# A change to a kernel

A Trainium2 kernel in Tile. Each change is traced through the code before it is run; then its result is given, and at the end why.

## The inputs

The reference program's inputs, by name, type and shape:

~~~text
L0_attn_x: float32 [4, 2048, 256]
L0_attn_sin: float32 [1369, 16]
L0_attn_cos: float32 [1369, 16]
L0_attn_w_qkv: float32 [256, 768]
L0_attn_b_qkv: float32 [768]
L0_attn_w_proj: float32 [256, 256]
L0_attn_b_proj: float32 [256]
L0_ffn_w_gate: float32 [704, 256]
L0_ffn_w_up: float32 [704, 256]
L0_ffn_w_down: float32 [256, 704]
~~~

## The kernel

This version passes the check below. Parts that the changes do not touch are left out, as marked.

~~~python
import itertools
from contextlib import ExitStack
import numpy as np
import concourse.bass as bass
import concourse.tile as tile
from concourse import mybir
from concourse.masks import make_identity
from concourse._compat import with_exitstack
F32 = mybir.dt.float32
F32R = mybir.dt.float32r
BF16 = mybir.dt.bfloat16
I32 = mybir.dt.int32
AF = mybir.ActivationFunctionType
ALU = mybir.AluOpType
AX = mybir.AxisListType
ET = mybir.EngineType
P = 128
BLK = 16
QW = 512
EPS = 1e-5
EXPO = 0x7F800000
ORDERED = {ET.PE, ET.Activation, ET.DVE, ET.Pool, ET.SP}
LEAD = 5
PITCH_FF = 34000.0
PITCH_QK0 = 20000.0
PITCH_QK1 = 20000.0
PITCH_QK = 34000.0
PITCH_W = 18000.0
NPR = 8
NQK = 2
NFF = 4
LATE = 2500.0
LATE_SUMS = 9000.0
MARGIN = 600.0
MARGIN_FF = 2000.0
MARGIN_LAST = 600.0
MARGIN_QK = 1500.0
MARGIN_G = 1000.0
MARGIN_BANK = 300.0
PATIENCE = 3000.0
AHEAD = 1500.0
ROOM = 600.0
ROOM_LAST = 600.0
ROOM_MOST = 1000.0
V_LATE = 10000.0
NEED_BY = 7
LOADS_LAST = 2
SHARE = 0.6
class Pace:
    def __init__(self):
        self.now = 0.0
        self.spent = {"pe": 0.0, "v": 0.0}
        self.free = {"v": 0.0, "s": 0.0, "g": 0.0, "d": 0.0}
    def on(self, engine, ns, ready=0.0):
        t = max(self.free[engine], self.now, ready) + ns
        self.free[engine] = t
        if engine == "v":
            self.spent["v"] += ns
        return t
    def pe(self, ns):
        self.now += ns
        self.spent["pe"] += ns
    def v(self, n, ready=0.0):
        return self.on("v", n / 0.96 + 66.0, ready)
    def s(self, n, ready=0.0):
        return self.on("s", n / 1.2 + 65.0, ready)
    def g(self, n, ready=0.0):
        return self.on("g", 2.11 * n + 145.0, ready) + MARGIN_G
    def v_first(self, n, ready=0.0):
        v, g = (max(self.free[e], self.now, ready) for e in "vg")
        return v + n / 0.96 + 66.0 <= g + 2.11 * n + 145.0
    def d(self, ready=0.0):
        return self.on("d", 600.0, ready) + 3000.0
class Side:
    def __init__(self, pace):
        self.pace = pace
        self.streams = []
        self.room = {}
    def add(self, gen, first=False, margin=lambda: MARGIN):
        self.streams.insert(0 if first else len(self.streams), [gen, 0.0, first, margin])
    def step(self, e):
        got = next(e[0], True)
        self.streams.remove(e)
        if got is not True:
            e[1] = got[0] if isinstance(got, tuple) else got + e[3]() if got else 0.0
            self.streams.insert(0 if e[2] else len(self.streams), e)
    def call(self, room=ROOM):
        now, spent = self.pace.now, self.pace.spent
        self.room = {k: min(self.room.get(k, 0.0) + room, ROOM_MOST) for k in spent}
        for e in list(self.streams):
            if e[1] <= now and (e[2] or min(self.room.values()) > 0.0):
                before = dict(spent)
                self.step(e)
                for k in spent:
                    self.room[k] -= spent[k] - before[k]
    def drain(self, until=lambda: False):
        while self.streams and not until():
            e = min(self.streams, key=lambda e: e[1])
            self.pace.now = max(self.pace.now, e[1]) + 100.0
            self.step(e)
@with_exitstack
def tile_attn_fp4ffn_postln(
    ctx: ExitStack,
    tc: tile.TileContext,
    x: bass.AP,
    xT: bass.AP,
    tabT: bass.AP,
    w_qk: bass.AP,
    w_first: bass.AP,
    b_first: bass.AP,
    w_v: bass.AP,
    b_qk: bass.AP,
    b_v: bass.AP,
    w_proj: bass.AP,
    b_proj: bass.AP,
    w_gate: bass.AP,
    w_up: bass.AP,
    w_down: bass.AP,
    out: bass.AP,
):
    nc = tc.nc
    B, N, C = x.shape
    DH, _, NR = tabT.shape
    FF = w_gate.shape[0]
    HD = DH // 2
    HP = P // 2
    H = C // DH
    NG = w_qk.shape[1]
    HG = H // NG
    NT = N // P
    NQ = N // QW
    TQ = QW // P
    CC = C // P
    PRE = N - NR
    RB = PRE // QW
    FC = -(-FF // P)
    FH = FF // 2
    WR = 88
    NWR = FF // WR
    SCALE = 1.0 / float(np.sqrt(DH))
    KR = 3 * DH
    KS = KR + 2
    ND = QW
    HQ = QW // 2
    NS = ND + 2 * QW
    DV = DH + 1
    NQP, NKP, NKL, NVP, NVL = 3, 3, 3, 4, 6
    NU = H
    TU = 2 * TQ
    KL = FF - (FC - 1) * P
    assert DH == BLK and 2 * HG * DH == P and NQ == 4 and KS <= HP and 2 * KL == P and FF % WR == 0 and FH <= QW and B > 1
    PS = bass.MemoryType.PSUM
    pace = Pace()
    side = Side(pace)
    const = ctx.enter_context(tc.tile_pool(name="const", bufs=1))
    dram = ctx.enter_context(tc.tile_pool(name="dram", bufs=2, space=bass.MemoryType.DRAM))
    ctx.enter_context(tc.manual_schedule(engines=ORDERED))
    ps_o = ctx.enter_context(tc.tile_pool(name="ps_o", bufs=1, space=PS))
    ps_r = ctx.enter_context(tc.tile_pool(name="ps_r", bufs=6, space=PS))
    ps_f = ctx.enter_context(tc.tile_pool(name="ps_f", bufs=1, space=PS))
    def bank():
        return ps_r.tile([P, QW], F32, tag="bank", name="bank")
    at_item, side_free = [0], [0.0, None]
    def side_bank():
        patience = pace.now + PATIENCE
        while at_item[0] < len(items) and pace.now < side_free[0]:
            if pace.now > patience:
                return bank()
            yield (min(side_free[0], pace.now + 1000.0),)
        if at_item[0] == len(items):
            return bank()
        side_free[:] = 1.0e12, ps_f.tile([P, QW], F32, tag="side", name="side")
        return side_free[1]
    def side_done(pt, t):
        if pt is side_free[1]:
            side_free[:] = t + MARGIN_BANK, None
        return t
    def hold(ins):
        if ins.ins.engine not in ORDERED:
            tc.keep_in_program_order(ins)
    def mm(out, lhsT, rhs, start, stop):
        nc.tensor.matmul(out, lhsT=lhsT, rhs=rhs, start=start, stop=stop)
        n = int(np.prod(rhs.shape[1:]))
        pace.pe(n / 0.6 + 10.0 if rhs.dtype == F32 else n / 2.4 + 12.0)
    def mm3(out, lhsT, rhs):
        n = len(lhsT)
        for k in range(n):
            (ah, al), (bh, bl) = lhsT[k], rhs[k]
            mm(out, ah, bh, k == 0, False)
            mm(out, ah, bl, False, False)
            mm(out, al, bh, False, k == n - 1)
    def mm2(outs, lhsTs, rhss):
        for k, (out, lhsT, rhs) in enumerate(zip(outs, lhsTs, rhss)):
            mul = nc.tensor.matmul(out, lhsT=lhsT, rhs=rhs, start=True, stop=True)
            if k:
                hold(mul)
        pace.pe(int(np.prod(rhss[0].shape[1:])) / 2.4 + 20.0)
    def move(out, in_, ready=0.0):
        hold(nc.sync.dma_start(out=out, in_=in_))
        return pace.d(ready)
    def flip(out, in_, idn):
        nc.tensor.transpose(out, in_, idn)
        pace.pe(165.0)
    wp = [const.tile([P, CC, C], F32R, name=f"wp{k}") for k in range(2)]
    wgu = [const.tile([P, 2, CC, FF], F32R, name=f"wgu{k}") for k in range(2)]
    wd = [const.tile([P, FC, C], F32R, name=f"wd{k}") for k in range(2)]
    bp = const.tile([P, C], F32, name="bp")
    ident = const.tile([P, P], F32, name="ident")
    nhalf = const.tile([P, 1], F32, name="nhalf")
    bvc = const.tile([P, CC], F32, name="bvc")
    qps = [const.tile([P, 2 * QW], F32R, name=f"qp{i}") for i in range(NQP)]
    kps = [const.tile([P, N + ND], F32R, name=f"kp{i}") for i in range(NKP)]
    vps = [const.tile([P, NT, DV], F32, name=f"vp{i}") for i in range(NVP)]
    po = ps_o.tile([P, QW], F32, name="po")
    wk = ctx.enter_context(tc.tile_pool(name="wk", bufs=2))
    pp = ctx.enter_context(tc.tile_pool(name="pp", bufs=NPR))
    rp = ctx.enter_context(tc.tile_pool(name="rp", bufs=1))
    mp = ctx.enter_context(tc.tile_pool(name="mp", bufs=3))
    fw = ctx.enter_context(tc.tile_pool(name="fw", bufs=1))
    early = ExitStack()
    ec = early.enter_context(tc.tile_pool(name="ec", bufs=1))
    ew = early.enter_context(tc.tile_pool(name="ew", bufs=1))
    T0 = RB * QW
    wqk = [ec.tile([P, CC, NG, P], F32R, name=f"wqk{k}") for k in range(2)]
    wv = [ec.tile([P, CC, C], F32R, name=f"wv{k}") for k in range(2)]
    bqk = ec.tile([P, NG + 3], F32, name="bqk")
    tab = ec.tile([P, 2, QW], F32, name="tab")
    sin_sb, cos_sb = tab[:, 0], tab[:, 1]
    vst = ec.tile([P, H, TQ, DV], F32, name="vst")
    def x_part(k):
        return ew.tile([P, CC, QW], F32R, tag=f"x{k}", name=f"x{k}")
    def staging():
        return ec.tile([P, CC, QW], F32, tag="xs", name="xs")
    late = []
    def ff_tile(tag, cols, dtype=F32):
        pool = late[0] if tag.endswith(str(NFF)) else fw
        return pool.tile([P, cols], dtype, tag=tag, name=tag)
    def wide_tile(tag, dtype=F32, cols=FC * P):
        return ff_tile(tag, cols, dtype)
    w_qk_c = w_qk.rearrange("(c p) g m -> p c g m", p=P)
    w1 = fw.tile([P, CC, P], F32, tag="xr0", name="w1")
    w1_rot = fw.tile([P, CC, P], F32, tag="xr1", name="w1_rot")
# ... lines 243 to 245 left out
    tab_1 = {
        RB + k: pool.tile([P, 2, QW], F32, tag=tag, name="tab_1")
# ... lines 248 to 272 left out
    for _ in range(2):
# ... lines 274 to 283 left out
    def fetch_rest():
        wqk_f.append(staging().rearrange("p c (g m) -> p c g m", g=NG))
        loads = [(wqk_f[0], w_qk_c), (bqk[:, :NG], b_qk)]
        loads.append((wp_f, w_proj.rearrange("(c p) f -> p c f", p=P)))
        loads.append((bp, b_proj.partition_broadcast(P)))
        loads.append((bvc, b_v.rearrange("(c p) -> p c", p=P)))
        for out_, in_ in loads:
            move(out_, in_)
    turned = {}
# ... lines 293 to 314 left out
    def halve(parts, src, tt=None):
        if tt is nc.gpsimd:
            tt.tensor_copy(parts[0], src)
        else:
            nc.scalar.copy(parts[0], src)
        (tt or nc.vector).tensor_tensor(parts[1], src, parts[0].bitcast(F32), ALU.subtract)
    def both(n, out, in0, in1, op, ready=0.0, fast=False):
        if fast and pace.v_first(n, ready):
            nc.vector.tensor_tensor(out, in0, in1, op)
            return pace.v(n, ready)
        nc.gpsimd.tensor_tensor(out, in0, in1, op)
        return pace.g(n, ready)
    def quantize(u, src, y, rows, nb, fast=False, again=0, wait=False):
        n = nb * BLK
        def blocks(t):
            return t.rearrange("p (n k) -> p n k", k=BLK)
        def wide(t):
            return t[:rows].rearrange("p (n u) -> p n u", u=1).broadcast_to([rows, nb, BLK])
# ... lines 333 to 347 left out
        def each(out, in0, in1, op, t):
            done = 0.0
            for engine, cost, k0, k1 in parts:
                engine.tensor_tensor(out[:, k0:k1], in0[:, k0:k1], in1[:, k0:k1], op)
                done = max(done, cost((k1 - k0) * BLK, t))
            return done
# ... lines 354 to 369 left out
    def prepare_weights():
# ... lines 371 to 384 left out
        for m, w in enumerate((w_gate, w_up)):
            for r in range(NWR):
                start = pace.now
                nat = fw.tile([P, C], F32, tag=f"xr{u}", name="wn")
# ... lines 389 to 419 left out
    def split_x(src):
        while units or pending_units:
            yield pace.now + 300.0
        xh, xl = x_part(0), x_part(1)
        for c in range(CC):
            halve([xh[:, c, :], xl[:, c, :]], src[c], nc.gpsimd)
            pace.g(QW)
            yield pace.g(QW)
        return xh, xl
    def project_qk(w, b, blk, g, xx):
        tt = nc.gpsimd
        pt = yield from side_bank()
        mm3(pt, [[w[:, c, g, :] for w in wqk] for c in range(CC)], [[t[:, c, :] for t in xx] for c in range(CC)])
        pending_units.pop()
        q = ew.tile([P, QW], F32, tag=f"q{w}", name="q")
        nc.scalar.activation(q, pt, AF.Identity, bias=bqk[:, g : g + 1])
        t = side_done(pt, pace.s(QW))
        if blk >= RB:
            rot = ew.tile([P, QW], F32, tag=f"rot{w}", name="rot")
# ... lines 439 to 450 left out
        if blk * HQ < ND:
            d = ew.tile([P, QW], F32, tag=f"rot{w}", name="d")[:, :HQ]
# ... lines 453 to 455 left out
    def cut_out(w, b, g, q, col):
        n = q.shape[1]
        part = ew.tile([P, 2, QW], F32R, tag=f"part{w}", name="part")[:, :, :n]
# ... lines 459 to 475 left out
    def project_v(b, t, xx):
        pt = yield from side_bank()
        cols = slice(t % TQ * P, (t % TQ + 1) * P)
        mm3(pt[:, :C], [[x[:, c, cols] for x in xx] for c in range(CC)], [[w[:, c, :] for w in wv] for c in range(CC)])
        yield from keep_v(b, t, pt, True)
    def keep_v(b, t, pt, side=False):
        nc.scalar.copy(vst[:, :, t % TQ, 0:DH], pt[:, :C].rearrange("p (h d) -> p h d", h=H))
        t1 = pace.s(C)
        if side:
            side_done(pt, t1)
        if t % TQ == TQ - 1:
            yield t1
            t1 = move(
                vscratch[b][:, :, t + 1 - TQ : t + 1, :].rearrange("h p t d -> p h (t d)"),
                vst.rearrange("p h t d -> p h (t d)"),
            )
        yield t1
    def start_batch(b):
        if b == 0:
            scratch[b] = dram.tile([2, NG, P, N + ND], F32, tag="qk0", name="qk")
        else:
            scratch[b] = dram.tile([2, 2 * H, DH, N + ND], F32, tag="qk", name="qk")
        vscratch[b] = dram.tile([H, P, NT, DV], F32, tag="v", name="v")
    units, pending_units = [], []
    done = {}
    def project_units(w):
        while True:
            while not units:
                yield pace.now + 300.0
            unit = units.pop(0)
            if unit is None:
                return
            pending_units.append(unit)
            yield from project_qk(w, *unit)
            b, blk, g, _ = unit
            done[b, g] = done.get((b, g), 0) + 1
            if done[b, g] == NQ:
                ready.add((b, g))
    def prepare(b, groups, pitch, with_v):
        start = pace.now
        n = 0
        last = None
        for blk in range(NQ):
            yield start + n * pitch
            xs = staging()
            r = LATE + move(xs, xT[b, :, blk * QW : (blk + 1) * QW].rearrange("(c p) n -> p c n", p=P))
            if blk >= RB:
                while last is not None and turned.get(last[0], 0) < last[1]:
                    yield pace.now + 300.0
                yield from fetch_tables(blk)
                last = (b, blk), len(groups) + turned.get((b, blk), 0)
            yield r
            xx = yield from split_x([xs[:, c, :] for c in range(CC)])
            for k, g in enumerate(groups):
                yield start + n * pitch
                while len(units) > 1:
                    yield pace.now + 300.0
                n += 1
                units.append((b, blk, g, xx))
                if with_v:
                    yield from project_v(b, blk * TQ + k, xx)
    def first_qk(blk):
        xs = first_x[blk]
        pt = bank()
        for c in range(CC):
            mm(pt, w1[:, c], xs[c], c == 0, c == CC - 1)
        q = pp.tile([P, QW], F32, tag="pr", name="q")
        if blk < RB:
            nc.scalar.activation(q, pt, AF.Identity, bias=bqk[:, NG : NG + 1])
            t = pace.s(QW)
        else:
            rot = pp.tile([P, QW], F32, tag="pr", name="rot")
            nc.vector.scalar_tensor_tensor(q, pt, bqk[:, NG : NG + 1], tab_1[blk][:, 1], ALU.add, ALU.mult)
            pace.v(QW)
            on = slice(max(PRE - blk * QW, 0), QW)
            pr = bank()
            for c in range(CC):
                mm(pr[:, on], w1_rot[:, c], xs[c][:, on], c == 0, c == CC - 1)
            nc.vector.scalar_tensor_tensor(
                rot[:, on], pr[:, on], bqk[:, NG + 1 : NG + 2], tab_1[blk][:, 0, on], ALU.add, ALU.mult
            )
            t = pace.v(QW)
            yield t
            nc.vector.tensor_tensor(q[:, on], q[:, on], rot[:, on], ALU.add)
            t = pace.v(QW)
        yield t
        cuts = [(q, ND + blk * QW)]
        if blk * HQ < ND:
            d = ew.tile([P, QW], F32, tag=f"rot{blk}", name="d")[:, :HQ]
            nc.gpsimd.tensor_tensor(d, q[:, :HQ], q[:, HQ:], ALU.subtract)
            pace.g(HQ)
            cuts.append((d, blk * HQ))
        for k, (v, col) in enumerate(cuts):
            n = v.shape[1]
            tt, cost = (nc.gpsimd, pace.g) if k or blk < RB else (nc.vector, pace.v)
            if k:
                part = mp.tile([P, QW], F32, tag="more", name="part").bitcast(F32R)
                parts = [part[:, i * HQ : (i + 1) * HQ] for i in range(2)]
            elif blk < 3:
                if blk < 2:
                    part = ew.tile([P, 2, QW], F32R, tag=f"part{blk}", name="part")
                else:
                    part = qps[2].rearrange("p (i n) -> p i n", i=2)
                parts = [part[:, i] for i in range(2)]
            else:
                parts = [wide_tile(f"qy{i}", F32R)[:, :QW] for i in (2, 3)]
            nc.scalar.copy(parts[0], v)
            yield pace.s(n)
            tt.tensor_tensor(parts[1], v, parts[0].bitcast(F32), ALU.subtract)
            yield cost(n)
            seg = col >= NS
            for i in range(2):
                move(
                    first[seg][i, :, :, col - seg * NS : col - seg * NS + n].rearrange("h d n -> (h d) n"),
                    parts[i].bitcast(F32),
                )
    def first_v(blocks, at=0.0):
        yield at
        for t in blocks:
            pt = bank()
            cols = slice(t % TQ * P, (t % TQ + 1) * P)
            for c in range(CC):
                mm(pt[:, :C], first_x[t // TQ][c][:, cols], wv_f[:, c, :], c == 0, c == CC - 1)
            yield from keep_v(0, t, pt)
    def first_rest():
        for c in range(CC):
            halve([w[:, c] for w in wqk], wqk_f[0][:, c], nc.gpsimd)
            pace.g(QW)
            yield pace.g(QW)
        for blk in range(NQ):
            if blk >= RB:
                while blk > RB and turned.get((0, blk - 1), 0) < 1:
                    yield pace.now + 300.0
                yield from fetch_tables(blk)
            xx = yield from split_x(first_x[blk])
            units.append((0, blk, 1, xx))
            while len(units) > 1:
                yield pace.now + 300.0
        while turned.get((0, NQ - 1), 0) < 1:
            yield pace.now + 300.0
        halve(wv, wv_f, nc.gpsimd)
        pace.g(CC * C)
        yield pace.g(CC * C)
        side.add(prepare_weights(), margin=margin_qk)
    items = [(b, h0, f) for b in range(1) for h0 in range(0, H, 2) for f in range(2)]
    items += [(b, h0, f) for b in range(1, B - 1) for f in range(2) for h0 in range(0, H, 2)]
    items = [
        (b, tuple((h0 + s, 2 * f + r) for r in range(2) for s in range(2))) for b, h0, f in items
    ]
    for c in range(NQ):
        items += [(B - 1, tuple((h0 + j, c) for j in range(NQ))) for h0 in range(0, H, NQ)]
    kfree, vfree = list(kps), list(vps)
    shifted = set()
    rows, vals = {}, {}
    def load_item(i):
        b, chunks = items[i]
        moves = []
        def source(s, h, p, n, k, cols):
            at = h // HG * 2 * HG + s * HG + h % HG
            src = scratch[b][p : p + n, at, :, cols]
            return src if n == k else src.broadcast_to([k, DH, cols.stop - cols.start])
        def parts(s):
            return ((0, 2, 0, 2), (2, 1, 0, 1)) if s else ((0, 2, 0, 1), (2, 1, 1, 1))
        def fetch(s, h, cols, t):
            for r, k, p, n in parts(s):
                dst = t[:, : cols.stop - cols.start].bitcast(F32)
                r0 = h % 2 * HP
                if b > 0:
                    yield move(dst[r0 + r * DH : r0 + (r + k) * DH], source(s, h, p, n, k, cols))
                    continue
                for half in range(2):
                    at = half * HP + s * HP // 2 + h % HG * HD
                    src = scratch[b][p : p + n, h // HG, at : at + HD, cols]
                    if n < k:
                        src = src.broadcast_to([k, HD, cols.stop - cols.start])
                    at = r0 + (half * 3 + r) * HD
                    yield move(dst[at : at + k * HD], src)
        def fetch_first(s, h, cols, t, seg):
            c0, c1 = max(cols.start, seg * NS), min(cols.stop, NS if seg == 0 else N + ND)
            for r, k, p, n in parts(s):
                src = first[seg][p : p + n, s * HG + h, :, c0 - seg * NS : c1 - seg * NS]
                if n < k:
                    src = src.broadcast_to([k, DH, c1 - c0])
                r0 = h % 2 * HP
                yield move(
                    t[r0 + r * DH : r0 + (r + k) * DH, c0 - cols.start : c1 - cols.start].bitcast(F32), src
                )
        keys = slice(0, N + ND)
        qp = qps[i % NQP]
        if b < B - 1:
            h0, c = chunks[0]
            heads, cols = (h0, h0 + 1), slice(ND + c * QW, ND + (c + 2) * QW)
            kept = b == 0 and c > 0
            kt = rows[i - 1][1][0] if kept else kfree.pop(0)
            rows[i] = qp, [kt, kt]
            for seg in range(2) if (b, h0 // HG) == (0, 0) else (None,):
                for h in heads:
                    if not kept:
                        moves.append(fetch(1, h, keys, kt) if seg is None else fetch_first(1, h, keys, kt, seg))
                    if seg is None:
                        moves.append(fetch(0, h, cols, qp))
                    elif seg == c // 2:
                        moves.append(fetch_first(0, h, cols, qp, seg))
        else:
            kts = [kfree.pop(0) for _ in range(2)]
            rows[i] = qp, kts
            for j, (h, c) in enumerate(chunks):
                kt = kts[j // 2]
                if j % 2 == 0 and any(kt is t for t in bare):
                    bare.pop(0)
                    for r0 in (KR, HP + KR):
                        move(kt[r0 : r0 + KS - KR, :].bitcast(F32), kps[0][r0 : r0 + KS - KR, :].bitcast(F32))
                moves.append(fetch(1, h, keys, kt))
                moves.append(
                    fetch(
                        0,
                        h,
                        slice(ND + c * QW, ND + (c + 1) * QW),
                        qp[:, j // 2 * QW : (j // 2 + 1) * QW],
                    )
                )
        yield from chain(moves)
    def load_values(i):
        b, chunks = items[i]
        if b == 0 and chunks[0][1]:
            vals[i] = vals[i - 1]
            return
        vs = {}
        for h, c in chunks:
            if h not in vs:
                vs[h] = vfree.pop(0)
                move(vs[h], vscratch[b][h])
        vals[i] = [vs[h] for h, c in chunks]
    def release(tiles, free):
        for t in tiles:
            if not any(t is u for u in free):
                free.append(t)
    def shift(i, mx):
        qp = rows[i][0]
        neg = wk.tile([P, 2, TU], F32, tag="neg", name="neg")
        sp = wk.tile([P, 2, 2, TU], F32, tag="sp", name="sp")
        nc.vector.tensor_reduce(neg, mx, AX.X, ALU.max, negate=True)
        nc.vector.tensor_copy(sp[:, :, 0].bitcast(F32R), neg)
        nc.vector.tensor_tensor(sp[:, :, 1].bitcast(F32R), neg, sp[:, :, 0], ALU.subtract)
        yield pace.v(600) + 1500.0
        pt = bank()[: 4 * TU, :P]
        st = wk.tile([4 * TU, P], F32R, tag="st", name="st")
        flip(pt, sp.rearrange("p h r t -> p (h r t)"), ident)
        nc.scalar.copy(st, pt)
        yield pace.s(P)
        for s in range(2):
            move(
                qp[s * HP + KR : s * HP + KS, :]
                .bitcast(F32)
                .rearrange("r (t p) -> r t p", p=P),
                st[s * 2 * TU : (s + 1) * 2 * TU].bitcast(F32),
            )
        shifted.add(i)
    def maxima():
        for i in range(len(items)):
            qp, kts = rows[i]
            mx = wk.tile([P, 2, TU, NQ], F32, tag="mx", name="mx")
            for s in range(2):
                nc.vector.memset(mx[:, s, :, 0], -3.0e38)
            order = [(t, kc) for t in range(TU) for kc in (0, 1, 3, 2)]
            if i == 0:
                order.sort(key=lambda e: (e[1] % 2, e[0]))
                orders = order, order
            else:
                orders = order, order[-3:-1] + order[:-3] + order[-1:]
            more = {}
            for n, steps in enumerate(zip(*orders)):
                qs, keys, pms = [], [], []
                for s, (t, kc) in enumerate(steps):
                    r = slice(s * HP, s * HP + KR)
                    kt = kts[t // TQ][r]
                    key = kt[:, ND + kc * QW : ND + (kc + 1) * QW]
                    if kc == 0:
                        key = kt[:, :ND]
                    elif kc == 1:
                        key = kt[:, ND + 2 * QW : ND + 3 * QW]
                    elif kc == 2:
                        key = kt[:, ND : ND + 2 * QW].rearrange("p (c n) -> p c n", c=2)[:, :, HQ:]
                    keys.append(key)
                    qs.append(qp[r, t * P : (t + 1) * P])
                    pms.append(bank())
                mm2(pms, qs, keys)
                for s, ((t, kc), pm) in enumerate(zip(steps, pms)):
                    if kc == 0:
                        more[s] = mp.tile([P, ND], F32, tag="more", name="more")
                        nc.scalar.activation(more[s], pm, AF.Relu)
                        pace.s(ND)
                    elif kc == 2:
                        nc.vector.tensor_tensor_reduce(
                            more[s], pm, more[s], 1.0, -3.0e38, ALU.add, ALU.max, mx[:, s, t, kc : kc + 1]
                        )
                        pace.v(ND + 130)
                    else:
                        nc.vector.tensor_reduce(mx[:, s, t, kc : kc + 1], pm, AX.X, ALU.max)
                        pace.v(QW)
                if n == len(order) - 1:
                    side.add(shift(i, mx), first=True)
                yield
    sums, weights = {}, {}
    def normalize(u, y, fast=False):
        st = ff_tile(f"st{u}", nc.vector.BN_STATS_DIM)
        mv = ff_tile(f"mv{u}", nc.vector.BN_AGGR_DIM)
        rs = ff_tile(f"rs{u}", 1)
        nc.vector.bn_stats(st, y)
        nc.vector.bn_aggr(mv, st)
        t = pace.v(C + 80)
        nc.gpsimd.tensor_scalar(rs, mv[:, 1:2], EPS, None, ALU.add)
        nc.gpsimd.tensor_tensor(rs, rs, nhalf, ALU.pow)
        pace.g(0, t)
        if not fast:
            nc.gpsimd.tensor_scalar(y, y, mv[:, 0:1], rs, ALU.subtract, ALU.mult)
            return pace.g(C)
        yield pace.g(0)
        nc.vector.tensor_scalar(y, y, mv[:, 0:1], rs, ALU.subtract, ALU.mult)
        return pace.v(C)
    def cuts(u, tag):
        t = wide_tile(f"{tag}{u}", F32R)
        return [t[:, k * C : (k + 1) * C].rearrange("p (c n) -> p c n", c=CC) for k in range(2)]
    def attended(u, b, t, xr, late=0):
        move(xr, x[b, t * P : (t + 1) * P, :])
        o = wide_tile(f"qy{u}")[:, : CC * P].rearrange("p (c n) -> p c n", c=CC)
        su = wide_tile(f"qm{u}")[:, : CC * P].rearrange("p (c n) -> p c n", c=CC)
        j, cols = t // TQ, slice(t % TQ * P, (t % TQ + 1) * P)
        HC = H // CC
        ks = [P] * CC
        for c in range(CC):
            h0, h1 = c * HC, min((c + 1) * HC, H - late)
            ks[c] = (h1 - h0) * DH
            src = sums[b][j, h0:h1, 0:DH, cols]
            inv = weights[b][j, h0:h1, cols].rearrange("h (u n) -> h u n", u=1)
            move(o[: ks[c], c, :], src)
            r = move(su[: ks[c], c, :], inv.broadcast_to([h1 - h0, DH, P]))
        yield r + LATE
        oT = cuts(u, "h")
        parts = [slice(0, CC)] if not late else [slice(c, c + 1) for c in range(CC)]
        for c in parts:
            k = ks[c.start]
            hold(nc.gpsimd.tensor_tensor(o[:k, c], o[:k, c], su[:k, c], ALU.mult))
            r = pace.g((c.stop - c.start) * P, r)
        hold(nc.gpsimd.tensor_tensor(xr, xr, bp, ALU.add))
        pace.g(C)
        for c in parts:
            k = ks[c.start]
            halve([a[:k, c] for a in oT], o[:k, c], nc.gpsimd)
            pace.g((c.stop - c.start) * P)
            r = pace.g((c.stop - c.start) * P)
        yield r
        pt = yield from side_bank()
        mm3(
            pt[:, :C],
            [[a[:k, c, :] for a in oT] for c, k in enumerate(ks)],
            [[w[:k, c, :] for w in wp] for c, k in enumerate(ks)],
        )
        nc.vector.tensor_tensor(xr, pt[:, :C], xr, ALU.add)
        side_done(pt, pace.v(C))
        yield
    def feed_forward(u, b, t, xr, fast=False):
        yield (yield from normalize(u, xr, fast))
        dq = wide_tile(f"qy{u}")[:, :C]
        yield from quantize(u, xr, dq, P, C // BLK, fast)
        pt = yield from side_bank()
        for c in range(CC):
            flip(pt[:, c * P : (c + 1) * P], dq[:, c * P : (c + 1) * P], ident)
        xqT = cuts(u, "qy")
        halve(xqT, pt[:, :C].rearrange("p (c n) -> p c n", c=CC))
        r = side_done(pt, pace.v(C, pace.s(C)))
        xqT = [[a[:, c, :] for a in xqT] for c in range(CC)]
        yield r
        h = wide_tile(f"h{u}")[:, :FF]
        th = wide_tile(f"qm{u}")[:, :FF]
        for half in range(2):
            cols = slice(half * FH, (half + 1) * FH)
            pt = pg = yield from side_bank()
            mm3(pg[:, :FH], xqT, [[w[:, 0, c, cols] for w in wgu] for c in range(CC)])
            nc.scalar.activation(th[:, cols], pg[:, :FH], AF.Tanh, scale=0.5)
            r = pace.s(FH)
            nc.vector.scalar_tensor_tensor(
                th[:, cols], th[:, cols], 1.0, pg[:, :FH], ALU.add, ALU.mult
            )
            side_done(pt, pace.v(FH, r))
            yield
            pt = pu = yield from side_bank()
            mm3(pu[:, :FH], xqT, [[w[:, 1, c, cols] for w in wgu] for c in range(CC)])
            nc.vector.scalar_tensor_tensor(
                h[:, cols], pu[:, :FH], 0.5, th[:, cols], ALU.mult, ALU.mult
            )
            side_done(pt, pace.v(FH))
            yield
        hq = wide_tile(f"qy{u}")
        yield from quantize(u, h, hq, P, FF // BLK, fast, KL // BLK)
        hqT = [
            wide_tile(f"{k}{u}", F32R).rearrange("p (f t) -> p f t", f=FC) for k in ("h", "qm")
        ]
        for f0 in range(0, FC, TQ):
            pt = yield from side_bank()
            n = min(TQ, FC - f0)
            for f in range(n):
                flip(pt[:, f * P : (f + 1) * P], hq[:, (f0 + f) * P : (f0 + f + 1) * P], ident)
            halve(
                [a[:, f0 : f0 + n, :] for a in hqT],
                pt[:, : n * P].rearrange("p (f t) -> p f t", f=n),
            )
            r = side_done(pt, pace.v(n * P, pace.s(n * P)))
            yield
# ... lines 885 to 898 left out
    def margin_ff():
        left = len(items) - at_item[0]
        return MARGIN_FF if left > NU else MARGIN_LAST if left > NQ else MARGIN
    def margin_qk():
        return MARGIN_QK if NU <= at_item[0] < len(items) - NQ else MARGIN
# ... lines 904 to 907 left out
    def feed_forwards(u):
        while True:
            while not ffq:
                yield pace.now + 500.0
            at, b, t = ffq.pop(0)
            if at is None:
                return
# ... lines 915 to 922 left out
    def weigh(i, half, kt, prs):
        n = QW if half is None else HQ
        for j in reversed(range(NQ)):
            mul = nc.tensor.matmul(
                po[32 * j : 32 * j + DV, (half or 0) * HQ :][:, :n],
                lhsT=vals[i][j][:, kt, :],
                rhs=prs[j],
                start=(kt == 0),
                stop=(kt == NT - 1),
            )
            if j < NQ - 1:
                hold(mul)
        pace.pe(2.3 * n)
        if kt == NT - 1:
            if half is None:
                b, chunks = items[i]
                if b > 0 or chunks[0][1]:
                    release(vals[i], vfree)
                vals.pop(i)
                raw = rp.tile([P, QW], F32, tag="raw", name="raw")
                nc.scalar.copy(raw, po)
                side.add(keep(i, raw, pace.s(QW)), True, margin_qk)
            else:
                last_heads(half)
    def keep(i, raw, t):
        b, chunks = items[i]
        if b not in sums:
            sums[b] = dram.tile([NQ, H, 32, QW], F32, tag="o", name="o")
            weights[b] = dram.tile([NQ, H, QW], F32, tag="w", name="w")
# ... lines 952 to 959 left out
        w = rp.tile([P, NT], F32, tag="w", name="w")
# ... lines 961 to 986 left out
    def prepare_last():
        wf, wh, wl, sel = (vfree.pop(0).rearrange("p t d -> p (t d)") for _ in range(4))
        nc.vector.memset(wf[:, :C], 0.0)
        for j in range(NQ):
            r = move(wf[32 * j : 32 * j + DH, :C], w_proj[(H - NQ + j) * DH : (H - NQ + j + 1) * DH, :])
        yield r
        parts = [w.bitcast(F32R)[:, :C] for w in (wh, wl)]
        halve(parts, wf[:, :C], nc.gpsimd)
        pace.s(C)
        nc.vector.tensor_copy(
            sel[:, :P].rearrange("p (j r) -> p j r", r=32),
            ident.rearrange("p (j r) -> p j r", r=32)[:, :, DH : DH + 1].broadcast_to([P, NQ, 32]),
        )
        yield pace.g(C)
        lasts.append((parts, sel[:, :P]))
    def last_heads(half):
        if not lasts:
            side.drain(lambda: lasts)
        (parts, sel), = lasts
        cols = slice(half * HQ, (half + 1) * HQ)
        ends = mp.tile([P, QW], F32, tag="more", name="last")
        raw, su = ends[:, :HQ], ends[:, HQ:]
        nc.scalar.copy(raw, po[:, cols])
        pace.s(HQ)
        ps = bank()
        mm(ps[:, :HQ], sel, raw, True, True)
        for k in range(HQ // P):
            at = slice(k * P, (k + 1) * P)
            nc.vector.reciprocal(su[:, at], ps[:, at])
            r = pace.v(6 * P)
        def finish(k, r):
            t = NT - (2 - half) * HQ // P + k
            while t not in tails:
                yield pace.now + 300.0
            u, xr = tails[t]
            at = slice(k * P, (k + 1) * P)
            o = wide_tile(f"qy{u}")[:, :P]
            r = both(P, o, raw[:, at], su[:, at], ALU.mult, r, True)
            yield r
            oT = cuts(u, "h")
            nc.scalar.copy(oT[0][:, 0], o)
            r = pace.s(P)
            yield r
            yield both(P, oT[1][:, 0], o, oT[0][:, 0].bitcast(F32), ALU.subtract, r, True)
            pt = bank()
            mm3(pt[:, :C], [[a[:, 0, :] for a in oT]], [parts])
            nc.vector.tensor_tensor(xr, pt[:, :C], xr, ALU.add)
            pace.v(C)
            yield
            yield from feed_forward(u, B - 1, t, xr, True)
        for k in range(HQ // P):
            side.add(finish(k, r), True)
    def chain(gens):
        for gen in gens:
            yield from gen
    def run(*gens):
        live = [[gen, 0.0] for gen in gens]
        while live:
            e = min(live, key=lambda e: e[1])
            pace.now = max(pace.now, e[1])
            got = next(e[0], True)
            if got is True:
                live.remove(e)
            else:
                e[1] = got + MARGIN if got else pace.now
    mxs = maxima()
    bare_done = []
    def groups(i):
        b, chunks = items[i]
        return [(b, g) for g in (range(NG) if b == B - 1 else [chunks[0][0] // HG])]
    def is_ready(i):
        return i >= len(items) or all(g in ready for g in groups(i))
    def need(i):
        if i >= len(items):
            return ()
        b, chunks = items[i]
        if not is_ready(i):
            side.drain(lambda: is_ready(i))
        if b == B - 1 and not bare_done:
            bare_done.append(True)
            units.extend([None] * NQK)
            side.drain(lambda: not units)
            early.close()
            late.append(ctx.enter_context(tc.tile_pool(name="late", bufs=1)))
            for k in range(NKL):
                t = late[0].tile([P, N + ND], F32R, name=f"kl{k}")
                kfree.append(t)
                bare.append(t)
            side.add(feed_forwards(NFF), margin=margin_ff)
            vfree.extend(late[0].tile([P, NT, DV], F32, name=f"vl{k}") for k in range(NVL))
        return load_item(i)
    first = [
        dram.tile([2, 2 * HG, DH, n], F32, tag=f"first{k}", name="first")
        for k, n in enumerate((NS, N + ND - NS))
    ]
    run(*(first_qk(blk) for blk in range(NQ)))
    ready.add((0, 0))
    start_batch(0)
    for _ in need(0):
        pass
    fetch_rest()
    run(first_v(range(NT // 2)))
    side.add(first_v(range(NT // 2, NT), pace.now + V_LATE), True)
    start_batch(1)
    side.add(
        chain(
            [
                first_rest(),
                prepare(0, range(2, NG), PITCH_QK0, False),
                prepare(1, range(NG), PITCH_QK1, True),
            ]
        ),
        margin=margin_qk,
    )
    for w in range(NQK):
        side.add(project_units(w), margin=margin_qk)
    for k in range(TU * NQ):
        next(mxs)
        pace.now += 800.0
        side.call()
    for _ in need(1):
        pass
    for _ in range(LEAD * 2):
        next(mxs, None)
        pace.now += 800.0
        side.call()
    load_values(0)
    for u in range(NFF):
        side.add(feed_forwards(u), margin=margin_ff)
    pending = None
    for i in range(len(items)):
        b, chunks = items[i]
        qp, kts = rows[i]
        at_item[0] = i
        if i not in shifted:
            side.drain(lambda: i in shifted)
        if i % NU == 0 and 0 < b < B - 1:
            start_batch(b + 1)
            side.add(prepare(b + 1, range(NG), PITCH_QK, True), margin=margin_qk)
        loads = None
        halves = (None,) if i < len(items) - 1 else (0, 1)
        for half, kt in itertools.product(halves, range(NT)):
            if kt > 0 and not half and loads is None and (is_ready(i + 2) or kt == NEED_BY):
                loads = need(i + 2)
            if kt == 1 and not half:
                if i + 1 < len(items):
                    load_values(i + 1)
                else:
                    side.add(prepare_last(), True, margin_qk)
            if loads is not None:
                for _ in itertools.islice(loads, LOADS_LAST):
                    pass
            prs = [None] * NQ
            n, n0 = (QW, 0) if half is None else (HQ, half * HQ)
            at = slice(ND + kt * P, ND + (kt + 1) * P)
            scs = []
            for r in range(2):
                if half is None or r == 0:
                    scs = [bank() for _ in range(2)]
                c0 = r * QW + n0
                hs = [slice(s * HP, s * HP + KS) for s in range(2)]
                cut = slice(0, n) if half is None else slice(r * n, (r + 1) * n)
                mm2(
                    [sc[:, cut] for sc in scs],
                    [kts[r][h, at] for h in hs],
                    [qp[h, c0 : c0 + n] for h in hs],
                )
                if half is None or r == 1:
                    for s in range(2):
                        pr = pp.tile([P, QW], F32, tag="pr", name="pr")
                        nc.scalar.activation(pr, scs[s], AF.Exp, scale=SCALE)
                        pace.s(QW)
                        if half is None:
                            prs[2 * r + s] = pr
                        else:
                            prs[s], prs[2 + s] = pr[:, :n], pr[:, n:]
            room = ROOM if b < B - 1 else ROOM_LAST
            next(mxs, None)
            side.call(room)
            if pending is not None:
                weigh(*pending)
            next(mxs, None)
            side.call(room)
            pace.now = max(pace.now, pace.free["s"] - AHEAD)
            pending = (i, half, kt, prs)
        for _ in loads:
            pass
        if b > 0 or chunks[0][1]:
            release(rows.pop(i)[1], kfree)
    ffq.extend([(None, 0, 0)] * (NFF + 1 - len(tails)))
    weigh(*pending)
    at_item[0] = len(items)
    side.drain()
def kernel(**inputs):
    import concourse.bacc as _bacc
    from concourse.bass_utils import run_bass_kernel_spmd as _run
    a = {k[len("L0_attn_") if k.startswith("L0_attn_") else len("L0_ffn_") :]: np.asarray(v)
         for k, v in inputs.items()}
    C = a["x"].shape[-1]
    DH = a["sin"].shape[-1]
    HD = DH // 2
    H = C // DH
    G = H // 4
    w_qk = a["w_qkv"][:, : 2 * C].reshape(C, 2, G, 4, 2, HD)
    b_qk = a["b_qkv"][: 2 * C].reshape(2, G, 4, 2, HD)
    w_1, b_1 = w_qk[:, :, 0], b_qk[:, 0]
    w_first = np.stack([v.reshape(C, -1) for v in (w_1, w_1[..., ::-1, :])], axis=1)
    b_first = [v.reshape(-1) for v in (b_1, b_1[..., ::-1, :])]
    sign = np.where(np.arange(len(b_first[0])) % DH < HD, -1, 1).astype(b_qk.dtype)
    w_qk = w_qk.transpose(0, 2, 4, 1, 3, 5).reshape(C, G, -1)
    b_qk = b_qk.transpose(3, 0, 2, 4, 1).reshape(-1, G)
    ins = {
        "x": a["x"],
        "xT": a["x"].transpose(0, 2, 1),
        "tabT": np.stack([a["sin"].T, a["cos"].T], axis=1),
        "w_qk": w_qk,
        "w_first": w_first,
        "b_first": np.column_stack(b_first + [sign]),
        "w_v": a["w_qkv"][:, 2 * C :],
        "b_qk": b_qk,
        "b_v": a["b_qkv"][2 * C :],
        "w_proj": a["w_proj"],
        "b_proj": a["b_proj"],
        "w_gate": a["w_gate"],
        "w_up": a["w_up"],
        "w_down": a["w_down"],
    }
    nc = _bacc.Bacc("TRN2", target_bir_lowering=False, num_devices=1)
    arrays, args = {}, []
    for name, v in ins.items():
        v = np.ascontiguousarray(v)
        arrays[f"in_{name}_dram"] = v
        args.append(
            nc.dram_tensor(
                f"in_{name}_dram", v.shape, mybir.dt.from_np(v.dtype), kind="ExternalInput"
            ).ap()
        )
    args.append(nc.dram_tensor("out_0_dram", a["x"].shape, F32, kind="ExternalOutput").ap())
    with tile.TileContext(nc, schedule_with_timeline_sim=True) as tc:
        tile_attn_fp4ffn_postln(tc, *args)
    r = _run(nc, [arrays], core_ids=[0])
    return r.results[0]["out_0_dram"]
~~~

## The check

Each version is built for the chip and then run in the instruction-level simulator with its race detector on. The run must end, and the outputs must be finite and agree with the reference within bounds. A version can fail by a data race, a semaphore race, a deadlock, NaN or inf, wrong values, a read of memory that it has not written, or a refusal by the build. The simulator fills memory that was never written with NaN and refuses most reads of bytes that still belong to an earlier tile. Tile gives a tile its slot at its first write; tiles of one tag take their slots in the order in which the code first writes them, while other ready work may be reordered; a deadlock over slots is found when the kernel is built.

## Change 1, to the kernel above

~~~diff
--- before.py
+++ after.py
@@ -39,8 +39,7 @@
 MARGIN_BANK = 300.0
 PATIENCE = 3000.0
 AHEAD = 1500.0
-ROOM = 600.0
-ROOM_LAST = 600.0
+ROOM = 1000.0
 ROOM_MOST = 1000.0
 V_LATE = 10000.0
 NEED_BY = 7
@@ -1160,13 +1159,12 @@
                             prs[2 * r + s] = pr
                         else:
                             prs[s], prs[2 + s] = pr[:, :n], pr[:, n:]
-            room = ROOM if b < B - 1 else ROOM_LAST
-            next(mxs, None)
-            side.call(room)
+                if r == 0:
+                    side.call()
             if pending is not None:
                 weigh(*pending)
-            next(mxs, None)
-            side.call(room)
+            for _ in range(2):
+                next(mxs, None)
             pace.now = max(pace.now, pace.free["s"] - AHEAD)
             pending = (i, half, kt, prs)
         for _ in loads:
~~~

### Trace

1. The hunks.
 - Constants: `ROOM` goes 600 to 1000 and `ROOM_LAST` goes. `ROOM` is the default of `Side.call(self, room=ROOM)`.
 - Main loop: two `side.call(room)` become one `side.call()` under `if r == 0`, between the two score pairs. The two `next(mxs, None)` both move after `weigh`. Touched: emission order over PSUM tag `bank` (6 slots), `side` (1), tag `pr` (8), and the side streams' timing. No shape, operand or index changes.

2. Names. The only printed uses of `ROOM_LAST` were its definition and the removed `room = ...` line. `ROOM` is defined before class `Side`, so the default binds. The calls before the main loop also get 1000, capped by `ROOM_MOST` 1000. No new operand appears.

3. Maxima count. NQ=4 and QW=512 give N=2048, NT=16, TQ=4, TU=8, so 32 steps per item. Before the loop 32+10=42 steps are emitted. Each kt still emits 2. Item 2 starts with step 65, in item 0 at kt 11, as before. `rows[i+2]` exists by kt 7 through `kt == NEED_BY`. The order against `islice(loads, LOADS_LAST)` at the top of kt is kept, or the reads come later.

4. Do late loads let `maxima` read a row not yet written? For b == 0 an item with new keys outside group 0 has 16 moves, two per kt; by kt 11 all are out only if `loads` starts by kt 4. Starting at kt 7 gives 10, and item 4 takes the fresh `kps[2]`. So group (0,1) must be ready by kt 4 of item 2. `first_rest` needs two weight halves and eight `split_x` halves of about 2.5 us plus margin each, with projections: roughly 70 to 80 us. The 42 early calls take about 43 us, and items 0 and 1 about 42 us each (PE per kt: 466+1178+466). Item 2 starts near 130 us. One step per kt costs a few us, so the slack holds. Groups 2 and 3 (pitch 20 us) finish well before items 6 and 10. Later batches have 8 moves, and 10 are out by kt 11. The last batch has 16, but its first eight cover `kts[0]`, which the early t use.

5. Values. `load_values` has no readiness test; it needs all `project_v` writes of the next batch. For a middle batch the pitch gives 16*34 = 544 us, against about 15*42 = 630 us or more before the first load. One step per 2.1 to 2.8 us is ample for the few steps per unit. The margin is thinner than with two calls but positive; the left-out table steps limit this estimate.

6. Banks at the new call, normal items. At `if r == 0` the two `scs` already have their `activation(pr, scs[s], AF.Exp...)` emitted, since `half is None`. No unread score bank precedes the side matmuls.

7. Banks, last item. With `half` 0 or 1, `scs` are made at r == 0, half written, and read only at r == 1. Now the side call lies between. Could the side work need those two slots before PE reaches r == 1? Four slots remain. Each stream steps once per call, and `finish` takes one `bank()`, runs `mm3` and its `tensor_tensor` without a yield; `feed_forward` works mostly on `ps_f`. A freed slot is reusable at once, so two held slots cannot close a cycle. Even strict rotation would need more than four banks in one call, while `maxima` is finished. Data survives too: `start=True` on the second column half clears bits, not data, as the Trainium skill's PSUM page says, and no other tile shares that bank.

8. Tag `pr`. Pending holds 4, the current kt takes 4, total 8; kt-2's four were read by the preceding `weigh`. The printed side streams in the main loop take none.

9. Single slots. `raw` is rewritten every 16 kt; `keep` is a first stream and gets 16 calls instead of 32. Its body is partly left out; a chain of a few DMA-length waits fits in 42 us. `shift(i)` is added at kt 10 and steps around kt 11, 13 and 14; if late, `side.drain(lambda: i in shifted)` finishes it.

10. Throughput. Side PE work per batch is about 165 us against 256 calls * 1000 ns. Side bank uses are about 170 for 256 calls, and `PATIENCE` falls back to `bank()`. Any feed-forward lag that remains goes to the final `side.drain()`.

11. Weighing. No certain fault was found. The riskiest new access is the side call while the last item's `scs` are unread, eased by `finish` reading its own bank before it yields and by `feed_forward` working mostly on `ps_f`. The remaining risk is timing: late V blocks or `keep` steps. The forecast is a pass.

Verdict before the run: it passes the check (chance of passing: 77 in 100).

### Result

The version read memory that it had not written, or went out of bounds.

~~~text
RuntimeError: Attempt to read data for sbuf tensor kl0_33218 (id: 5103) accessed memory that's potentially conflicting with
  - wqk1_114 (line 223, id: 27)
~~~

## Trying a fix

The message says that a read of `kl0` met bytes still owned by `wqk1` of the closed `early` pool. Step 4's last sentence is false. For every item but 0, `orders` gives s=1 the steps `order[-3:-1]`, both t=7, first. So kt 11 reads `kts[1]`, very likely `kl0`, at the last head's rows; moves 13 to 16 fill its keys and queries. Loads from `NEED_BY` 7 emit 2 per kt: 10 by kt 11. Sixteen need a start by kt 4. Removing the second `side.call(room)` likely delayed readiness beyond that. One repair is to emit 16 moves between kt 7 and kt 11: four per kt, since three give 15. This leaves the forced drain's place alone and also covers the 16-move items of b == 0.

~~~diff
--- before.py
+++ after.py
@@ -44,5 +44,5 @@
 V_LATE = 10000.0
 NEED_BY = 7
-LOADS_LAST = 2
+LOADS_LAST = 4
 SHARE = 0.6
 class Pace:
~~~

Loads starting at kt 7 now emit 4, 8, 12 and 16 moves by kt 10, before the item's first maxima at kt 11; earlier starts finish sooner. Tiles, slots and spaces are unchanged. Emitting moves sooner shifts `pace.d`, hence some side streams. The main remaining risk is a second fault hidden behind this one, such as V blocks loaded without a readiness test, or late `keep` steps. A pass is more likely than not. Chance of passing: 76 in 100.

The patched version passed the check.

The pass confirms that the move count was the fault. It does not show when the groups became ready, which rests partly on left-out lines; the patched version was not run on a chip. The patch cures the fault and keeps the change's single side call. It gives up the spread of two moves per kt. `NEED_BY` at 4 with two moves would also give 16 by kt 11, untested.

## Why change 1 failed

The rule is that Tile can make a read wait only for writes already emitted, so an item's loads must be emitted before `maxima` reads them. The fault comes from the `islice(loads, LOADS_LAST)` line and the rotated half of `orders`. Before the change, the lines were protected only by earlier readiness.

The message and the code decide the case: the write is emitted after the read. A chip would read leftover bytes into the maxima as well. The softmax shift may partly cancel that; its size was not run.

The trace in hindsight. Step 4 went wrong where it closed on "its first eight cover `kts[0]`, which the early t use". The first steps have an early `t` for `s == 0` only. Writing out the second entry of the printed `orders` tuple for n = 0 would have shown which moves the first step needs.

The step also never estimated when every group of the last batch is ready, although `groups(i)` demands `range(NG)` there. Step 10 compared total work with total calls, which does not bound that moment. Step 3's remark that the order of moves and reads is kept says nothing of when `loads` starts. Step 11 therefore named the wrong riskiest access. The patched version passed with a faster emission of the loads alone, so the side call between the score pairs, which step 11 feared most, needed no edit.

To carry over. When a change slows background work that gates loads, take the latest start the fallback allows, count the moves emitted before the first reader, and write out that reader's order for each half, rotated ones included.
